# A change to a kernel

A Trainium2 kernel in Tile. Each change is traced through the code before it is run; then its result is given, and at the end why.

## The inputs

From the reference program:

~~~python
kernel_name = 'mk_decoder_preln_d2_seqx_r4_5f9f77'
~~~

The reference program's inputs, by name, type and shape:

~~~text
x: float32 [8, 112, 512]
ctx_2048: float32 [8, 375, 512]
mask_BxS2_ik0: int32 [8, 375]
mask_BxS2_bk0: bool [8, 375]
L0_attn_wq: float32 [512, 512]
L0_attn_bq: float32 [512]
L0_attn_wk: float32 [512, 512]
L0_attn_bk: float32 [512]
L0_attn_wv: float32 [512, 512]
L0_attn_bv: float32 [512]
L0_attn_wo: float32 [512, 512]
L0_attn_bo: float32 [512]
L0_xattn_Wq: float32 [512, 512]
L0_xattn_bq: float32 [512]
L0_xattn_Wk: float32 [512, 512]
L0_xattn_bk: float32 [512]
L0_xattn_Wv: float32 [512, 512]
L0_xattn_bv: float32 [512]
L0_xattn_Wo: float32 [512, 512]
L0_xattn_bo: float32 [512]
L0_xattn_ln_gamma: float32 [512]
L0_xattn_ln_beta: float32 [512]
L0_xattn_residual_scale: float32 []
L0_ffn_ln1_w: float32 [512]
L0_ffn_ln2_w: float32 [512]
L0_ffn_Wq: float32 [512, 4096]
L0_ffn_Wk: float32 [512, 512]
L0_ffn_Wv: float32 [512, 512]
L0_ffn_Wo: float32 [4096, 512]
L0_ffn_Wr: float32 [512, 32]
L0_ffn_expert_bias: float32 [32]
L0_ffn_Wg: float32 [32, 512, 256]
L0_ffn_Wu: float32 [32, 512, 256]
L0_ffn_Wd: float32 [32, 256, 512]
L0_ffn_Wsg: float32 [512, 256]
L0_ffn_Wsu: float32 [512, 256]
L0_ffn_Wsd: float32 [256, 512]
L1_attn_Wq: float32 [512, 512]
L1_attn_Wk: float32 [512, 512]
L1_attn_Wv: float32 [512, 512]
L1_attn_Wo: float32 [512, 512]
L1_attn_learnable_bias: float32 [32, 256]
L1_attn_softmax_offset: float32 [32]
L1_xattn_norm_w: float32 [512]
L1_xattn_wq: float32 [512, 512]
L1_xattn_wk: float32 [512, 512]
L1_xattn_wv: float32 [512, 512]
L1_xattn_wo: float32 [512, 512]
L1_xattn_wg: float32 [512, 512]
L1_ffn_w_gate: float32 [2048, 512]
L1_ffn_w_up: float32 [2048, 512]
L1_ffn_w_down: float32 [512, 2048]
~~~

## The kernel

This version passes the check below. Parts that the changes do not touch are left out, as marked.

~~~python
from contextlib import ExitStack, contextmanager
from functools import partial
from itertools import chain
import numpy as np
import concourse.bass as bass
import concourse.tile as tile
from concourse import mybir
from concourse._compat import with_exitstack
from concourse.masks import make_causal_mask, make_identity
FP = mybir.dt.float32
BF = mybir.dt.bfloat16
U8 = mybir.dt.uint8
# ... lines 13 to 15 left out
AX = mybir.AxisListType
PSUM = bass.MemoryType.PSUM
P = 128
B, S, D = 8, 112, 512
S2 = 375
NT = B * S
NTT = NT // P
HALF = NT // 2
HB = B // 2
KC = D // P
NKC = 3
KEYS = S2 // NKC
TAIL = 96
EARLY = S2 - TAIL
NEXP, NI, TOPK = 32, 256, 8
# ... lines 31 to 33 left out
NROWS = 4
SLOTS_MIN = 66
SLOTS = -(-NBLK // NWB) * NWB
NEG = -1.0e30
STRUCK = -3.0e38
LAG = 5
@with_exitstack
def decoder(ctx: ExitStack, tc: tile.TileContext, a, out: bass.AP):
# ... lines 42 to 58 left out
    V, A, G, T = (Engine(e) for e in (nc.vector, nc.scalar, nc.gpsimd, nc.tensor))
# ... lines 60 to 64 left out
    const = ctx.enter_context(tc.tile_pool(name="const", bufs=1))
    xp = ctx.enter_context(tc.tile_pool(name="xp", bufs=1))
    wp = ctx.enter_context(tc.tile_pool(name="wp", bufs=6))
    act = ctx.enter_context(tc.tile_pool(name="act", bufs=1))
    sm = ctx.enter_context(tc.tile_pool(name="sm", bufs=3))
    rowp = ctx.enter_context(tc.tile_pool(name="rowp", bufs=3))
    work = [None]
    ps = ctx.enter_context(tc.tile_pool(name="ps", bufs=2, space=PSUM))
    @contextmanager
    def phase(name, waits="pool"):
        with tc.tile_pool(name=name, bufs=1, reuse_waits=waits) as stay, tc.tile_pool(
# ... lines 76 to 79 left out
    bank = [ps.tile([P, 512], FP, tag=f"bank{i}", name=f"bank{i}", bufs=1) for i in range(8)]
# ... lines 81 to 86 left out
    def sc_ps():
        return bank[2 + turn("sc")]
    def tp_ps():
        return bank[4 + turn("tp")]
    def o_ps():
        return bank[6:]
# ... lines 93 to 117 left out
    bq0, bk0, bq1, bk1, ln1w, ln2w, normw = (cols[:, 4 * i : 4 * i + 4] for i in range(7))
# ... lines 119 to 124 left out
    ident = const.tile([P, P], FP, tag="ident", name="ident")
# ... lines 126 to 132 left out
    causal4 = causal.unsqueeze(1).to_broadcast([S, 4, S])
    def rsqrt(dst, src, *terms):
        for i, (gain, add) in enumerate(terms):
# ... lines 136 to 143 left out
        for i, (gain, add) in enumerate(terms):
# ... lines 145 to 147 left out
        for _ in range(3):
# ... lines 149 to 153 left out
    def row_scales(src, root=rsqrt, terms=(ONCE,)):
# ... lines 155 to 160 left out
    def normed(dst, src, mvr, scale=None):
        V.tensor_scalar(dst, src, mvr[:, 0:1], mvr[:, 2:3] if scale is None else scale,
                        ALU.subtract, ALU.mult)
    def transpose_tile(hT, src, t, weight=None):
        tp = tp_ps()
        for c in range(KC):
            T.transpose(tp[:, c * P : (c + 1) * P], src[:, c * P : (c + 1) * P], ident)
        dst = hT[:, :, t * P : (t + 1) * P]
        tpv = tp.rearrange("p (c q) -> p c q", c=KC)
        if weight is None:
            A.copy(dst, tpv)
        else:
            V.tensor_tensor(dst, tpv, weight.unsqueeze(2).to_broadcast([P, KC, P]), ALU.mult)
    def normed_rows(bufs=3):
        return rowp.tile([P, D], FP, tag="xn", name="xn", bufs=bufs)
    def layernorm_T(hT, root=rsqrt):
# ... lines 177 to 182 left out
        return act.tile([P, KC, NT], FP, tag="hT", name="hT")
    def matmul_k(dst, lhs, rhs, n=KC):
        for k in range(n):
            T.matmul(dst, lhs(k), rhs(k), start=(k == 0), stop=(k == n - 1))
    def project_T(hT, w, c, half):
        pp = mm_ps()
        matmul_k(
            pp[:, :HALF],
            lambda k: w[:, k, c * P : (c + 1) * P],
            lambda k: hT[:, k, half * HALF : (half + 1) * HALF],
        )
        return pp[:, :HALF]
    def project_T_all(dst, hT, w, bias=None):
        for half in range(2):
# ... lines 197 to 210 left out
    def value_tile(rows, nh, dh, tag, chunks=1):
# ... lines 212 to 214 left out
    def softmax_exp(s, mx):
        V.tensor_tensor(s, s, mx.unsqueeze(2).to_broadcast(list(s.shape)), ALU.subtract)
        A.activation(s, s, AF.Exp)
    def transpose_probs(s, tag):
        tp = tp_ps()
        for j in range(4):
            T.transpose(tp[:S, j * S : (j + 1) * S], s[:, j, :], ident[:S, :S])
        pT = work[0].tile([S, 4, S], FP, tag=tag, name=tag, bufs=3)
        A.copy(pT, tp[:S, : 4 * S].rearrange("p (j q) -> p j q", j=4))
        return pT
# ... lines 225 to 246 left out
    def project_rows(hT, w, t, n=KC):
        pp = mm_ps()
        matmul_k(pp, lambda k: hT[:, k, t * P : (t + 1) * P], lambda k: w[:, k, :], n)
        return pp
    def self_values(hT, w, b, va, nh, dh, bias=None):
        pp = mm_ps()
        matmul_k(pp[:S, :], lambda k: hT[:, k, b * S : (b + 1) * S], lambda k: w[:, k, :])
        src = pp[:S, :].rearrange("p (h e) -> p h e", e=dh)
# ... lines 255 to 262 left out
        for j, sc in enumerate(scores):
# ... lines 264 to 267 left out
            mx = sm.tile([S, 4], FP, tag="mx", name="mx")
# ... lines 269 to 281 left out
        pT = work[0].tile([n, KC, S], FP, tag="pTt", name="pTt", bufs=6)
# ... lines 283 to 293 left out
    def all_of(pieces):
        while True:
            try:
                next(pieces)
            except StopIteration as end:
                return end.value
    def l0_self_attention():
        wq, wk_, wv, wo = (load_w(a[n], n) for n in ("a0_wq", "a0_wk", "a0_wv", "a0_wo"))
        with phase("a0") as p0:
# ... lines 303 to 308 left out
            qT = p0.tile([P, KC, NT], FP, tag="qT", name="qT")
            kT = p0.tile([P, KC, NT], FP, tag="kT", name="kT")
            oT = p0.tile([P, KC, NT], FP, tag="oT", name="oT")
# ... lines 312 to 318 left out
            def project_out():
                for t in range(NTT):
                    while finished[0] * S < (t + 1) * P:
                        yield
                    V.tensor_tensor(x[t], x[t], project_rows(oT, wo, t), ALU.add)
                    yield
# ... lines 325 to 336 left out
            waiting = None
            for b in range(B):
# ... lines 339 to 343 left out
                if waiting is not None:
                    averages_of(oT, *waiting)
                    finished[0] = b
                next(beside)
                waiting = b, va, probs
            averages_of(oT, *waiting)
# ... lines 350 to 355 left out
        kT = work[0].tile([P, KC, S2], FP, tag="kTx", name="kTx", bufs=1)
# ... lines 357 to 388 left out
    def any_early():
        with tc.tile_pool(name="early", bufs=1) as tmp:
# ... lines 391 to 401 left out
        rows = tmp.tile([KEYS, 1], FP, tag="emr", name="emr")
        V.tensor_reduce(rows, mf.rearrange("p b k -> p (b k)"), AX.X, ALU.add)
        one = tmp.tile([KEYS, 1], FP, tag="emo", name="emo")
        G.memset(one, 1.0)
        pp = sc_ps()
# ... lines 407 to 409 left out
        m1 = tmp.tile([1, B, S2], U8, tag="em1", name="em1")
# ... lines 411 to 424 left out
        for half in range(2):
# ... lines 426 to 437 left out
    def l0_cross_attention(early, y):
        wq, wk_, wv, wo = (load_w(a[n], n) for n in ("c0_wq", "c0_wk", "c0_wv", "c0_wo"))
        with phase("c0") as p0:
            qT = p0.tile([P, KC, NT], FP, tag="qT", name="qT")
# ... lines 442 to 471 left out
            oT = p0.tile([P, KC, NT], FP, tag="oT", name="oT")
            project_T_all(qT, hT, wq, bq1)
            hT = new_hT()
            def project_out(t, bank, root):
                pp = bank()
                matmul_k(pp, lambda k: oT[:, k, t * P : (t + 1) * P], lambda k: wo[:, k, :])
                d = work[0].tile([P, D], FP, tag="d", name="d")
                V.scalar_tensor_tensor(d, pp, rs, bo, ALU.mult, ALU.add)
                mvr = row_scales(d, root)
                yield
                V.scalar_tensor_tensor(d, d, mvr[:, 0:1], gamma, ALU.subtract, ALU.mult)
                V.scalar_tensor_tensor(x[t], d, mvr[:, 2:3], x[t], ALU.mult, ALU.add)
                return (yield from block_norm(y, t, root))
# ... lines 485 to 489 left out
            LATE = 4
# ... lines 491 to 496 left out
                den = sm.tile([S, 16], FP, tag="den", name="den")
# ... lines 498 to 504 left out
            def from_last_keys(stay):
# ... lines 506 to 512 left out
                far = stay.tile([TAIL + 1, 4 * S], FP, tag="far", name="far")
# ... lines 514 to 535 left out
                def average(b, va):
                    for j in range(4):
                        pT = pTs[4 * (b % 2) + j]
                        for c in range(KC):
                            h = 4 * c + j
                            T.matmul(po[h // 8][:S, h % 8 * 33 : h % 8 * 33 + 33], pT[:, c, :],
                                     va[:, h, :], start=True, stop=True)
                    return b, outputs(po)
                waiting = turning = None
# ... lines 545 to 548 left out
                with in_order():
                    for b in range(B):
# ... lines 551 to 564 left out
                        if waiting is not None:
                            turning = average(*waiting)
                        go_on(b - 3)
                        waiting = b, va
                    turn_outputs(oT, *turning, tp_ps())
                    turning = average(*waiting)
# ... lines 571 to 573 left out
            def from_all_keys():
                mbias, mscale = mask_terms(a["c0_mask"], KEYS, B * NKC, "ma")
                for b in range(B):
                    kT, cT = context_keys(b, wk_, bk1)
                    qbd = queries_by_head(b)
                    va = context_values(cT, wv, bv)
                    po = o_ps()
                    pending = None
                    for c in range(KC):
                        pT = work[0].tile([KEYS, NKC, 4, S], FP, tag="pTx", name="pTx", bufs=1)
                        for kc in range(NKC):
                            i = b * NKC + kc
                            sc = sc_ps()
# ... lines 587 to 592 left out
                            A.activation(e, e, AF.Exp, bias=mbias[:, i : i + 1],
                                         scale=mscale[:, i : i + 1])
# ... lines 595 to 603 left out
            late = [(all_of(project_out(t, mm_ps, rsqrt)), t) for t in range(LATE, NTT)]
        return hT, late
    def by_early(early, name, last_keys, all_keys):
        n = nc.values_load(early[0:1, 0:1], min_val=0, max_val=B * S2)
        outer = work[0]
        with tc.If(n < 1) as no_early:
            with tc.tile_pool(name=f"{name}s", bufs=1) as stay, tc.tile_pool(name=f"{name}t", bufs=2) as w:
                work[0] = w
                last_keys(stay)
        with no_early.Else():
            with tc.tile_pool(name=f"{name}a", bufs=2) as w:
                work[0] = w
                all_keys()
        work[0] = outer
    far_keys = tc.dram_tile([P, KC, B, TAIL], FP, name="far_keys")
    far_values = tc.dram_tile([TAIL, B, D], FP, name="far_values")
    def last_contexts(pool, half):
        cT = pool.tile([P, HB, KC, TAIL], FP, tag=f"cTk{half}", name=f"cTk{half}")
        for i in range(HB):
            nc.sync.dma_start(cT[:, i], a["ctxT"][half * HB + i][:, :, EARLY:])
        return cT
    def last_keys(contexts, wk_):
        for half, cT in enumerate(contexts):
            bs = slice(half * HB, (half + 1) * HB)
            for c in range(KC):
                pp = mm_ps()
                matmul_k(pp[:, : HB * TAIL], lambda k: wk_[:, k, c * P : (c + 1) * P],
                         lambda k: cT[:, :, k, :])
                kT = normed_rows()
                A.copy(kT[:, : HB * TAIL], pp[:, : HB * TAIL])
                nc.sync.dma_start(far_keys[:, c, bs, :].rearrange("p b k -> p (b k)"),
                                  kT[:, : HB * TAIL])
    def last_values(b, cT, wv):
        pp = tp_ps()
        matmul_k(pp[:TAIL, :], lambda k: cT[:, k, :], lambda k: wv[:, k, :])
        yield
        va = normed_rows()
# ... lines 641 to 646 stand in the diff
        xn = normed_rows()
        normed(xn, x[t], mvr, mvr[:, 3:4])
        shift = sm.tile([P, 1], FP, tag="shift", name="shift", bufs=8)
        V.tensor_scalar(shift, mvr[:, 0:1], mvr[:, 2:3], -1.0, ALU.mult, ALU.mult)
        A.activation(y[t], x[t], AF.Identity, bias=shift, scale=mvr[:, 2:3])
        return xn
    def l0_block(yp, y, hT, late):
        weights = tc.dram_tile([NEXP * P, 3 * KC * NI], FP, name="weights")
        accs = [tc.dram_tile([NT + P, D], FP, name=f"acc{i}") for i in range(2)]
        constants = []
        l0_block_attention(y, hT, late, weights,
                           lambda: constants.extend(expert_constants(yp, accs)))
        l0_block_experts(yp, y, weights, accs, constants)
    def rope_halves(dst, pp):
        src = pp.rearrange("p (b q) -> p b q", q=S)
        d = dst.rearrange("p (b q) -> p b q", q=S)
        V.tensor_tensor(d, src, cos0.unsqueeze(1).to_broadcast([P, HB, S]), ALU.mult)
        qs = work[0].tile([P, HB, S], FP, tag="qs", name="qs")
        for lo, hi in ((0, 64), (64, 0)):
            V.tensor_tensor(
                qs[lo : lo + 64], src[hi : hi + 64],
                sin0[lo : lo + 64].unsqueeze(1).to_broadcast([64, HB, S]), ALU.mult,
            )
# ... lines 670 to 677 stand in the diff
            def project_queries(qT, wq, i):
# ... lines 679 to 740 stand in the diff
                if hg < 7:
# ... lines 742 to 763 stand in the diff
            c = sm.tile([P, 2], FP, tag="rms", name="rms", bufs=8)
            A.activation(sq, src[t], AF.Square, scale=D**-0.5, accum_out=c[:, 0:1])
            rsqrt(c[:, 1:2], c[:, 0:1], ONCE)
            xn = normed_rows()
            V.tensor_scalar_mul(xn, src[t], c[:, 1:2])
            nc.sync.dma_start(rows[t * P : (t + 1) * P, :D], xn)
            transpose_tile(hT, xn, t, weight)
    def expert_constants(pool, accs):
# ... lines 772 to 775 left out
        wgus = wp.tile([P, 2, KC, NI], FP, tag="w", name="wgus")
        wds = wp.tile([P, 2, D], FP, tag="w", name="wds")
# ... lines 778 to 780 left out
        zero = normed_rows()
# ... lines 782 to 785 left out
    def l0_block_experts(yp, y, weights, accs, constants):
        with phase("e0") as p0:
            wbuf = [p0.tile([P, 3, KC * NI], FP, tag=f"wb{i}", name=f"wb{i}") for i in range(NWB - 2)]
            sort = ExitStack()
            sp = sort.enter_context(tc.tile_pool(name="sort", bufs=1))
# ... lines 791 to 807 left out
            part = counted("part", P, 1, 0, 1, 1)
# ... lines 809 to 811 left out
            before = sp.tile([P, P], BF, tag="before", name="before")
            G.affine_select(out=before, in_=ones, compare_op=ALU.is_gt, fill=0.0, base=0,
                            pattern=[[1, P]], channel_multiplier=-1)
            upto = sp.tile([NEXP, NEXP], BF, tag="upto", name="upto")
            G.affine_select(out=upto, in_=ones[:NEXP, :NEXP], compare_op=ALU.is_ge, fill=0.0,
                            base=0, pattern=[[1, NEXP]], channel_multiplier=-1)
# ... lines 818 to 832 left out
            wbuf.append(yp.tile([P, 3, KC * NI], FP, tag="y", name="wby"))
# ... lines 834 to 862 left out
            def fill(n):
                for _ in range(n):
                    next(shared, None)
            def product():
                dst, pg, pu = products.pop(0)
                sg = sp.tile([P, HALF], FP, tag="sg", name="sg", bufs=2)
                A.activation(sg, pg, AF.Silu)
                V.tensor_tensor(dst, sg, pu, ALU.mult)
# ... lines 871 to 877 left out
                    top = sm.tile([P, 8], FP, tag="top", name="top")
# ... lines 879 to 896 left out
                more = sm.tile([NEXP, NTT], FP, tag="more", name="more")
# ... lines 898 to 908 left out
                total = p0.tile([P, 1], I32, tag="total", name="total")
# ... lines 910 to 915 left out
                block = sp.tile([P, SLOTS], FP, tag="block", name="block")
# ... lines 917 to 919 left out
                first = sp.tile([P, NEXP], FP, tag="first", name="first")
# ... lines 921 to 1004 left out
                tok = sp.tile([P, SLOTS], FP, tag="tok", name="tok")
# ... lines 1006 to 1015 left out
                wbuf.append(act.tile([P, 3, KC * NI], FP, tag="hT", name="wbh"))
# ... lines 1017 to 1023 left out
            def turned(i):
                h = rows[i % NROWS]
                tp = tp_ps()
                for c in range(KC):
                    T.transpose(tp[:, c * P : (c + 1) * P], h[:, c * P : (c + 1) * P], ident)
                hbT = work[0].tile([P, KC, P], FP, tag="hbT", name="hbT", bufs=4)
                V.tensor_tensor(
                    hbT, tp.rearrange("p (c q) -> p c q", c=KC),
                    ln2w.unsqueeze(2).to_broadcast([P, KC, P]), ALU.mult,
                )
                return i, hbT
# ... lines 1035 to 1080 left out
            late = sort.enter_context(tc.tile_pool(name="late", bufs=1, reuse_waits="tile"))
# ... lines 1082 to 1086 left out
            def rest(lo):
                with tc.If(blocks > lo):
# ... lines 1089 to 1095 left out
                    if hi < SLOTS:
                        rest(hi)
            rest(SLOTS_MIN)
            with in_order():
                last_keys(contexts, c1_wk)
            for t in range(NTT):
                nc.sync.dma_start(x[t], accs[0][t * P : (t + 1) * P, :])
            odd = yp.tile([P, NTT, D], FP, tag="y", name="odd")
            for t in range(NTT):
# ... lines 1105 to 1155 stand in the diff
        )
        with phase("a1", "tile") as p0:
            qT = p0.tile([P, KC, NT], FP, tag="qT", name="qT")
            rows = p0.tile([S, 32, S], FP, tag="oT", name="rows")
            dist = p0.tile([S, 32, S], FP, tag="dist", name="dist")
            flip = p0.tile([S, S], FP, tag="flip", name="flip")
            G.memset(flip, 0.0)
            G.affine_select(
                out=flip, in_=flip, compare_op=ALU.not_equal, fill=1.0, base=1 - S,
# ... lines 1165 to 1167 left out
            for i in range(4):
                nc.sync.dma_start(
                    rows[:, 8 * i : 8 * i + 8],
# ... lines 1171 to 1196 left out
            kT = p0.tile([P, KC, NT], FP, tag="kT", name="kT")
            oT = p0.tile([P, KC, NT], FP, tag="oT", name="oT")
# ... lines 1199 to 1223 left out
            def project_out(t):
                pp = one_mm_ps()
                matmul_k(pp, lambda k: oT[:, k, t * P : (t + 1) * P], lambda k: wo[:, k, :])
                yield
                V.tensor_tensor(x[t], x[t], pp, ALU.add)
                yield
# ... lines 1230 to 1267 left out
            def divide(n):
                if not 0 <= n < STEPS:
                    return
                den = sm.tile([S, 4, KC], FP, tag="den", name="den")
                for j, s in enumerate(probs[n]):
                    V.tensor_reduce(den[:, j, :], s, AX.X, ALU.add)
                V.tensor_tensor(den, den, sinks[n], ALU.add)
                rec = sm.tile([S, 4, KC], FP, tag="rec", name="rec")
                V.reciprocal(rec, den)
                for j, s in enumerate(probs[n]):
                    G.tensor_tensor(s, s, rec[:, j, :].unsqueeze(2).to_broadcast([S, KC, S]),
                                    ALU.mult)
# ... lines 1280 to 1285 left out
                pT = work[0].tile([S, KC, S], FP, tag="pT", name="pT", bufs=12)
# ... lines 1287 to 1298 left out
            def average(b):
                pTs, pv = turned.pop(b), tp_ps()
                for c in range(KC):
                    for i in range(2):
                        for j in range(4):
                            va = vas[b % 2][i][:, 4 * c + j].rearrange("p i e -> p (i e)")
                            T.matmul(pv[32 * j : 32 * j + 32, c * S : (c + 1) * S], va,
                                     pTs[4 * i + j][:, c, :], start=(i == 0), stop=(i == 1))
                yield
                A.copy(oT[:, :, b * S : (b + 1) * S],
                       pv[:, : KC * S].rearrange("p (c q) -> p c q", c=KC))
                yield
# ... lines 1311 to 1385 left out
    def l1_cross_attention(early, hT):
        wg, wq, wo = (load_w(a[n], n) for n in ("c1_wg", "c1_wq", "c1_wo"))
        with phase("c1", "tile") as p0:
# ... lines 1389 to 1391 left out
            qT = p0.tile([P, KC, NT], FP, tag="qT", name="qT")
# ... lines 1393 to 1400 left out
            oT = p0.tile([P, KC, NT], FP, tag="oT", name="oT")
# ... lines 1402 to 1413 left out
            def project_out(t):
                pp = project_rows(oT, wo, t)
                yield
                V.scalar_tensor_tensor(gate[t], gate[t], 1.0, pp, ALU.add, ALU.mult)
                V.scalar_tensor_tensor(x[t], gate[t], 0.5, x[t], ALU.mult, ALU.add)
                yield
# ... lines 1420 to 1423 left out
            LATE = 5
# ... lines 1425 to 1457 left out
                def divide(b):
                    den = sm.tile([S, 4, KC], FP, tag="den", name="den")
                    for j, s in enumerate(probs[b]):
                        V.tensor_reduce(den[:, j, :], s, AX.X, ALU.add)
                    rec = sm.tile([S, 4, KC], FP, tag="rec4", name="rec4")
                    V.reciprocal(rec, den)
                    for j, s in enumerate(probs[b]):
                        G.tensor_tensor(s, s, rec[:, j, :].unsqueeze(2).to_broadcast([S, KC, TAIL]),
                                        ALU.mult)
# ... lines 1467 to 1469 left out
                def average(b):
                    pv, pTs = tp_ps(), turned.pop(b)
                    for c in range(KC):
                        for j in range(4):
                            h = 4 * c + j
                            T.matmul(
                                pv[32 * j : 32 * j + 32, c * S : (c + 1) * S],
                                va[:, b, 32 * h : 32 * h + 32], pTs[j][:, c, :],
                                start=True, stop=True,
                            )
                    A.mul(oT[:, :, b * S : (b + 1) * S],
                          pv[:, : KC * S].rearrange("p (c q) -> p c q", c=KC), masks[b][1])
# ... lines 1482 to 1512 left out
            def from_all_keys():
                wk_, wv = load_w(a["c1_wk"], "c1_wk"), load_w(a["c1_wv"], "c1_wv")
# ... lines 1515 to 1518 left out
                for b in range(B):
                    tok = slice(b * S, (b + 1) * S)
                    kT, cT = context_keys(b, wk_, None)
                    va = context_values(cT, wv, None)
                    mbias, some = mask_of(b, 0, "mbias")
                    po = o_ps()
                    def probabilities(c):
                        s = work[0].tile([S, 4, S2], FP, tag="sx", name="sx", bufs=1)
                        for j in range(4):
                            rows = slice(32 * j, 32 * j + 32)
                            sc = sc_ps()
# ... lines 1530 to 1535 left out
                        mx = sm.tile([S, 4], FP, tag="mx", name="mx")
# ... lines 1537 to 1539 left out
                    def average(c, s):
                        pT = work[0].tile([KEYS, NKC, 4, S], FP, tag="pTx", name="pTx", bufs=1)
                        for kc in range(NKC):
                            tp = tp_ps()
                            for j in range(4):
                                T.transpose(
                                    tp[:KEYS, j * S : (j + 1) * S],
                                    s[:, j, kc * KEYS : (kc + 1) * KEYS], ident[:S, :S],
                                )
                            A.copy(pT[:, kc], tp[:KEYS, : 4 * S].rearrange("p (j q) -> p j q", j=4))
                        context_average(po, c, pT, va)
                    for c in range(KC):
                        average(*probabilities(c))
                    finish(b, po, some)
                for t in range(LATE):
                    all_of(project_out(t))
            by_early(early, "c1", from_last_keys, from_all_keys)
            for t in range(LATE, NTT):
                all_of(project_out(t))
    def l1_feed_forward():
        with phase("f1") as p0:
# ... lines 1561 to 1590 stand in the diff
                    def take_gate(m, half, pp, more):
                        g = gates[m, half] = gp.tile([P, HALF], FP, tag="g", name="g", bufs=7)
                        if more is not None:
                            V.tensor_tensor(g, pp, more, ALU.add)
                            pp = g
                        A.activation(g, pp, AF.Silu)
                    def take_up(m, half, pp, more):
                        d = dst[:, m, half * HALF : (half + 1) * HALF]
                        g = gates[m, half]
                        if more is None:
                            V.tensor_tensor(d, pp, g, ALU.mult)
                        else:
                            V.tensor_tensor(more, pp, more, ALU.add)
                            G.tensor_tensor(d, more, g, ALU.mult)
                    yield projected(wg, p, (bank[0], bank[1], bank[2]), take_gate)
                    yield projected(wu, p, (bank[3], bank[4], bank[5]), take_up)
# ... lines 1607 to 1620 left out
            with tc.tile_pool(name="down", bufs=1) as dp:
                columns = [wp.tile([P, 8, NI], FP, tag="w", name="colsum") if i < 2 else
# ... lines 1623 to 1627 left out
                po = bank[6]
# ... lines 1629 to 1631 left out
                def two_tiles(p):
                    top, bottom = rows_of(2 * p), rows_of(2 * p + 1)
                    rows = [dp.tile([P, 8, P], FP, tag=f"rowsum{i}", name="rowsum", bufs=2)
                            for i in range(4)]
                    row_sums(lambda i: rows[i], top, bottom, G)
                    copies = [dp.tile([P, NI], FP, tag=f"ucopy{i}", name="ucopy", bufs=2)
                              for i in range(3)]
                    def take(m, n, pp, more):
                        d = x[2 * p + m][:, n * NI : (n + 1) * NI]
                        if more is not None:
                            G.tensor_tensor(d, d, more, ALU.add)
                        V.tensor_tensor(d, d, pp, ALU.add)
# ... lines 1644 to 1652 left out
    with tc.tile_pool(name="y", bufs=1) as yp:
# ... lines 1654 to 1701 left out
    for n, src in (("wq", "Wq"), ("wk", "Wk"), ("wv", "Wv"), ("wo", "Wo")):
# ... lines 1703 to 1715 left out
    for n, src in (("wg", "Wg"), ("wu", "Wu"), ("wd", "Wd")):
# ... lines 1717 to 1725 left out
    for n, src in (("wg", "w_gate"), ("wu", "w_up")):
# ... lines 1727 to 1744 left out
~~~

## The check

Each version is built for the chip and then run in the instruction-level simulator with its race detector on. The run must end, and the outputs must be finite and agree with the reference within bounds. A version can fail by a data race, a semaphore race, a deadlock, NaN or inf, wrong values, a read of memory that it has not written, or a refusal by the build. The simulator fills memory that was never written with NaN and refuses most reads of bytes that still belong to an earlier tile. Tile gives a tile its slot at its first write; tiles of one tag take their slots in the order in which the code first writes them, while other ready work may be reordered; a deadlock over slots is found when the kernel is built.

## Change 1, to the kernel above

~~~diff
--- before.py
+++ after.py
@@ -641,6 +641,67 @@
         A.copy(va[:TAIL], pp[:TAIL, :])
         nc.sync.dma_start(far_values[:, b, :], va[:TAIL])
         yield
+    def row_sums(dst, top, bottom, eng):
+        eng.tensor_tensor(dst(0), bottom[0], bottom[1], ALU.add)
+        eng.tensor_tensor(dst(1), dst(0), top[0], ALU.subtract)
+        eng.tensor_tensor(dst(2), top[0], bottom[0], ALU.subtract)
+        eng.tensor_tensor(dst(3), top[1], dst(1), ALU.subtract)
+    def column_sums(dst, left, right, eng):
+        eng.tensor_tensor(dst(0), right[0], left[0], ALU.subtract)
+        eng.tensor_tensor(dst(1), right[1], dst(0), ALU.subtract)
+        eng.tensor_tensor(dst(2), right[1], right[0], ALU.subtract)
+        eng.tensor_tensor(dst(3), left[1], dst(1), ALU.subtract)
+    def seven_products(banks, n, terms, top, bottom, rows, left, right, columns, copies, take):
+        a, b, c = (bank[:, :n] for bank in banks)
+        def product(dst, lhs, rhs, first=False, part=None):
+            for k in range(terms) if part is None else part:
+                T.matmul(dst, lhs(k), rhs(k), start=first and k == 0, stop=k == terms - 1,
+                         skip_group_check=True)
+        def copied(i):
+            A.copy(copies[i], a)
+            return copies[i]
+        product(a, top[0], left[0], first=True)
+        m1 = copied(0)
+        yield
+        product(c, rows[0], columns[0], first=True)
+        yield
+        product(a, rows[1], columns[1])
+        u2 = copied(1)
+        yield
+        few = range(terms if terms < 4 else terms // 2)
+        product(b, top[1], left[1], first=True, part=few)
+        if terms < 4:
+            take(0, 0, b, m1)
+        yield
+        product(a, rows[2], columns[2])
+        u3 = copied(2)
+        yield
+        take(1, 1, c, u3)
+        if terms >= 4:
+            product(b, top[1], left[1], part=range(len(few), terms))
+            take(0, 0, b, m1)
+        product(a, bottom[1], columns[3])
+        take(1, 0, a, None)
+        yield
+        product(c, rows[3], right[1])
+        take(0, 1, c, u2)
+    def in_turn(products):
+        last = iter(())
+        for one in products:
+            next(one)
+            all_of(last)
+            for _ in range(4):
+                next(one)
+            last = one
+        all_of(last)
+    def of(block):
+        return lambda k: block[:, k, :]
+    def blocks_of(w, p):
+        return [[w[:, 2 * k : 2 * k + 2, (2 * p + m) * P : (2 * p + m + 1) * P] for k in range(2)]
+                for m in range(2)]
+    def halves_of(hT):
+        return [[hT[:, 2 * k : 2 * k + 2, half * HALF : (half + 1) * HALF] for k in range(2)]
+                for half in range(2)]
     def block_norm(y, t, root):
         mvr = row_scales(x[t], root, (ONCE, twice(1e-5)))
         yield
@@ -670,8 +731,14 @@
         G.tensor_tensor(d, d, qs, ALU.add)
     def l0_block_attention(y, hT, late, weights, prepare):
         wk_, wv = load_w(a["f0_wk"], "f0_wk"), load_w(a["f0_wv"], "f0_wv")
+        far_k = tc.dram_tile([2, P, NT], FP, name="far_k")
+        far_v = tc.dram_tile([S, B, 2 * P], FP, name="far_v")
+        far_x = tc.dram_tile([NT, D], FP, name="far_x")
         with phase("f0", "tile") as p0:
-            kT = p0.tile([P, 4, NT], FP, tag="kT", name="kT")
+            def new_keys():
+                return p0.tile([P, NT], FP, tag="kT", name="kT", bufs=2)
+            def new_values():
+                return p0.tile([S, B, P], FP, tag="v", name="v", bufs=2)
             def new_queries(hg):
                 qT = p0.tile([P, 4, NT], FP, tag="qT", name="qT", bufs=2)
                 return qT, load_w(a["f0_wq"][hg], "f0_wq")
@@ -679,62 +746,159 @@
                 half, j = i // 4, i % 4
                 rope_halves(qT[:, j, half * HALF : (half + 1) * HALF], project_T(hT, wq, j, half))
             qT, wq = new_queries(0)
-            v = p0.tile([S, B, D], FP, tag="v", name="v")
-            for half in range(2):
-                for g in range(4):
-                    rope_halves(kT[:, g, half * HALF : (half + 1) * HALF], project_T(hT, wk_, g, half))
-                for j in range(4):
-                    project_queries(qT, wq, 4 * half + j)
-                if half == 0:
-                    for xn, t in late:
-                        transpose_tile(hT, xn, t, ln1w)
+            keys, values = [None, None], [new_values(), new_values()]
+            for j in range(4):
+                project_queries(qT, wq, j)
+            for xn, t in late:
+                transpose_tile(hT, xn, t, ln1w)
+            for t in range(NTT):
+                nc.sync.dma_start(far_x[t * P : (t + 1) * P, :], x[t])
+            for g in (3, 2, 1, 0):
+                kT = new_keys()
+                for half in range(2):
+                    rope_halves(kT[:, half * HALF : (half + 1) * HALF], project_T(hT, wk_, g, half))
+                if g < 2:
+                    keys[g] = kT
+                else:
+                    nc.sync.dma_start(far_k[g - 2], kT)
+                project_queries(qT, wq, 7 - g)
             for b in range(B):
                 pp = mm_ps()
                 matmul_k(pp[:S, :], lambda k: hT[:, k, b * S : (b + 1) * S], lambda k: wv[:, k, :])
-                A.copy(v[:, b, :], pp[:S, :])
-            def probabilities(hg, qT, b):
-                sc = sc_ps()
+                for g in range(2):
+                    A.copy(values[g][:, b, :], pp[:S, g * P : (g + 1) * P])
+                far = normed_rows()
+                V.tensor_copy(far[:S, : 2 * P], pp[:S, 2 * P :])
+                nc.sync.dma_start(far_v[:, b, :], far[:S, : 2 * P])
+            left, right = halves_of(hT)
+            tokens = [[right[0][:, kk, :] for kk in range(2)]] + [
+                [x[2 * i + kk][:, :HALF] for kk in range(2)] for i in range(3)
+            ]
+            for kk in range(2):
+                t, (b00, b10), (b01, b11) = [one[kk] for one in tokens], *(
+                    [b[:, kk, :] for b in half] for half in (left, right))
+                V.tensor_tensor(t[2], b11, b01, ALU.subtract)
+                V.tensor_tensor(t[0], b01, b00, ALU.subtract)
+                V.tensor_tensor(t[1], b11, t[0], ALU.subtract)
+                V.tensor_tensor(t[3], b10, t[1], ALU.subtract)
+            turns_of = {"ac": 0}
+            def product_banks():
+                turns_of["ac"] += 1
+                i = 2 * (turns_of["ac"] % 2)
+                return bank[i], bank[4], bank[i + 1]
+            def query_products(qT, wq, p):
+                top, bottom = blocks_of(wq, p)
+                sums = p0.tile([P, 4, 2, P], FP, tag="qsum", name="qsum", bufs=2)
+                row_sums(lambda i: sums[:, i], top, bottom, G)
+                yield
+                copies = [normed_rows()[:, :HALF] for _ in range(3)]
+                def take(m, half, pp, more):
+                    if more is not None:
+                        V.tensor_tensor(more, pp, more, ALU.add)
+                        pp = more
+                    rope_halves(qT[:, 2 * p + m, half * HALF : (half + 1) * HALF], pp)
+                yield from seven_products(
+                    product_banks(), HALF, 2, [of(w) for w in top], [of(w) for w in bottom],
+                    [of(sums[:, i]) for i in range(4)], [of(h) for h in left],
+                    [of(h) for h in right], [lambda kk, t=t: t[kk] for t in tokens], copies, take,
+                )
+                yield
+            def output_sums(wo):
+                sums = wp.tile([P, 4, 2, NI], FP, tag="w", name="osum")
+                column_sums(lambda i: sums[:, i],
+                            *([wo[:, 2 * k : 2 * k + 2, n * NI : (n + 1) * NI] for k in range(2)]
+                              for n in range(2)), V)
+                return sums
+            def output_products(oT, wo, columns, p):
+                top, bottom = ([oT[:, 2 * k : 2 * k + 2, (2 * p + m) * P : (2 * p + m + 1) * P]
+                                for k in range(2)] for m in range(2))
+                sums = p0.tile([P, 4, 2, P], FP, tag="osums", name="osums", bufs=2)
+                row_sums(lambda i: sums[:, i], top, bottom, G)
+                yield
+                copies = [p0.tile([P, NI], FP, tag=f"oc{i}", name="oc", bufs=1) for i in range(3)]
+                def take(m, n, pp, more):
+                    d = y[2 * p + m][:, n * NI : (n + 1) * NI]
+                    if more is not None:
+                        G.tensor_tensor(d, d, more, ALU.add)
+                    V.tensor_tensor(d, d, pp, ALU.add)
+                yield from seven_products(
+                    product_banks(), NI, 2, [of(o) for o in top], [of(o) for o in bottom],
+                    [of(sums[:, i]) for i in range(4)],
+                    *([of(wo[:, 2 * k : 2 * k + 2, n * NI : (n + 1) * NI]) for k in range(2)]
+                      for n in range(2)),
+                    [of(columns[:, i]) for i in range(4)], copies, take,
+                )
+                yield
+            def last_output(oT, wo):
+                yield
+                t = NTT - 1
+                pp = product_banks()[1]
+                for k in range(KC):
+                    T.matmul(pp, oT[:, k, t * P : (t + 1) * P], wo[:, k, :],
+                             start=(k == 0), stop=(k == KC - 1))
+                    if k == KC - 1:
+                        V.tensor_tensor(y[t], y[t], pp, ALU.add)
+                    yield
+            def scores(hg, qT, b):
                 tok = slice(b * S, (b + 1) * S)
                 for j in range(4):
-                    T.matmul(
-                        sc[:S, j * S : (j + 1) * S], qT[:, j, tok], kT[:, hg // 2, tok],
-                        start=True, stop=True,
-                    )
+                    T.matmul(bank[5][:S, j * S : (j + 1) * S], qT[:, j, tok], keys[hg // 2 % 2][:, tok],
+                             start=True, stop=True)
                 s = work[0].tile([S, 4, S], FP, tag="s", name="s", bufs=4)
                 V.scalar_tensor_tensor(
-                    s, sc[:S, : 4 * S].rearrange("p (j q) -> p j q", j=4),
-                    128.0**-0.5, causal4, ALU.mult, ALU.add,
+                    s, bank[5][:S, : 4 * S].rearrange("p (j q) -> p j q", j=4),
+                    -(128.0**-0.5), causal4, ALU.mult, ALU.subtract,
                 )
-                mx = sm.tile([S, 4], FP, tag="mx", name="mx")
-                V.tensor_reduce(mx, s, AX.X, ALU.max)
-                softmax_exp(s, mx)
+                mn = sm.tile([S, 4], FP, tag="mx", name="mn")
+                V.tensor_reduce(mn, s, AX.X, ALU.min)
                 den = sm.tile([S, 4], FP, tag="den", name="den")
-                V.tensor_reduce(den, s, AX.X, ALU.add)
+                for j in range(4):
+                    A.activation(s[:, j, :], s[:, j, :], AF.Exp, bias=mn[:, j : j + 1], scale=-1.0,
+                                 accum_out=den[:, j : j + 1])
+                return s, den
+            def divide(s, den):
                 rec = sm.tile([S, 4], FP, tag="rec", name="rec")
                 V.reciprocal(rec, den)
                 G.tensor_tensor(s, s, rec.unsqueeze(2).to_broadcast([S, 4, S]), ALU.mult)
-                return s
-            outs = o_ps()
-            def average(hg, oT, b, s):
-                pT = transpose_probs(s, "pT")
-                po = outs[b % 2]
-                kv = hg // 2
-                T.matmul(
-                    po[:, : 4 * S], v[:, b, kv * P : (kv + 1) * P],
-                    pT.rearrange("p j q -> p (j q)"), start=True, stop=True,
-                )
+            def turned(s):
+                for j in range(4):
+                    T.transpose(bank[6][:S, j * S : (j + 1) * S], s[:, j, :], ident[:S, :S])
+                pT = work[0].tile([S, 4, S], FP, tag="pT", name="pT", bufs=2)
+                A.copy(pT, bank[6][:S, : 4 * S].rearrange("p (j q) -> p j q", j=4))
+                return pT
+            def average(hg, oT, b, pT):
+                po = bank[7]
+                T.matmul(po[:, : 4 * S], values[hg // 2 % 2][:, b, :],
+                         pT.rearrange("p j q -> p (j q)"), start=True, stop=True)
                 A.copy(
                     oT[:, :, b * S : (b + 1) * S], po[:, : 4 * S].rearrange("p (j q) -> p j q", j=4)
                 )
-            def project_out(oT, wo, t):
-                V.tensor_tensor(y[t], y[t], project_rows(oT, wo, t), ALU.add)
-            halves = [a[n].rearrange("e p k n -> (e p) (k n)") for n in ("e0_wg", "e0_wu", "e0_wd")]
+            experts = [a[n].rearrange("e p k n -> (e p) (k n)") for n in ("e0_wg", "e0_wu", "e0_wd")]
             def gather_weights(step, s):
                 r = slice(step * P // 2, (step + 1) * P // 2)
                 nc.sync.dma_start(weights[step * P // 2 : step * P // 2 + 1, :: KC * NI], s[:1, 0, :3])
-                for i, src in enumerate(halves):
+                for i, src in enumerate(experts):
                     nc.sync.dma_start(weights[r, i * KC * NI : (i + 1) * KC * NI], src[r, :])
-            waiting, finished = [], []
+            fills, ready, spent, averaged = [], [], [0], [0]
+            def make_ready():
+                for pieces, _, need in fills[:2]:
+                    if pieces not in ready and averaged[0] >= need:
+                        ready.append(pieces)
+                        next(pieces)
+            def add(pieces, cost, need=0):
+                fills.append((pieces, cost, need))
+                make_ready()
+            def fill(upto):
+                while fills and spent[0] < upto and fills[0][0] in ready:
+                    pieces, cost, _ = fills[0]
+                    try:
+                        next(pieces)
+                        spent[0] += cost
+                    except StopIteration:
+                        fills.pop(0)
+                        make_ready()
+            QUERY, OUTPUT = 150, 86
+            waiting, rest = [], None
             for hg in range(8):
                 wo = load_w(a["f0_wo"][hg], "f0_wo")
                 oT = p0.tile([P, 4, NT], FP, tag="oT", name="oT", bufs=2)
@@ -742,22 +906,53 @@
                     qT_next, wq = new_queries(hg + 1)
                 else:
                     prepare()
+                done = hg * B
+                if rest:
+                    add(output_products(*rest, 1), OUTPUT, done - 3)
+                if hg < 7:
+                    add(query_products(qT_next, wq, 0), QUERY)
+                if rest:
+                    add(output_products(*rest, 2), OUTPUT, done - 1)
+                    add(last_output(*rest[:2]), OUTPUT, done)
+                if hg < 7:
+                    add(query_products(qT_next, wq, 1), QUERY)
+                total = spent[0] + 2 * 7 * QUERY * (hg < 7) + (14 + 4) * OUTPUT * (hg > 0) + 7 * OUTPUT
+                each = (total - spent[0]) / (3 * B)
+                base = spent[0]
                 for b in range(B):
-                    waiting.append((hg, oT, b, probabilities(hg, qT, b)))
-                    gather_weights(hg * B + b, waiting[-1][3])
-                    if hg < 7:
-                        project_queries(qT_next, wq, b)
-                    if len(waiting) > 2:
-                        average(*waiting.pop(0))
-                    if b < NTT:
-                        finished.append((oT, wo, b))
-                    if len(finished) > LAG:
-                        project_out(*finished.pop(0))
-                qT = qT_next
+                    if b == 3 and hg in (2, 4):
+                        kv = hg // 2 + 1
+                        keys[kv % 2], values[kv % 2] = new_keys(), new_values()
+                        nc.sync.dma_start(keys[kv % 2], far_k[kv - 2])
+                        nc.sync.dma_start(values[kv % 2], far_v[:, :, (kv - 2) * P : (kv - 1) * P])
+                    s, den = scores(hg, qT, b)
+                    waiting.append((hg, oT, b, s))
+                    gather_weights(hg * B + b, s)
+                    fill(base + each * (3 * b + 1))
+                    one = waiting.pop(0) if len(waiting) > 2 else None
+                    if one:
+                        pT = turned(one[3])
+                    fill(base + each * (3 * b + 2))
+                    if one:
+                        average(*one[:3], pT)
+                        averaged[0] += 1
+                        make_ready()
+                    divide(s, den)
+                    if b == 4:
+                        columns = output_sums(wo)
+                    if b == 5:
+                        add(output_products(oT, wo, columns, 0), OUTPUT, done + 3)
+                    fill(base + each * (3 * b + 3))
+                qT, rest = qT_next, (oT, wo, columns)
             for one in waiting:
-                average(*one)
-            for one in finished:
-                project_out(*one)
+                fill(spent[0] + 200)
+                average(*one[:3], turned(one[3]))
+            add(output_products(*rest, 1), OUTPUT)
+            add(output_products(*rest, 2), OUTPUT)
+            add(last_output(*rest[:2]), OUTPUT)
+            fill(10**6)
+            for t in range(NTT):
+                nc.sync.dma_start(x[t], far_x[t * P : (t + 1) * P, :])
     def rmsnorm_rows_T(hT, rows, src, weight):
         for t in range(NTT):
             sq = sc_ps()
@@ -1105,51 +1300,6 @@
                 nc.sync.dma_start(odd[:, t, :], accs[1][t * P : (t + 1) * P, :])
                 V.tensor_tensor(x[t], x[t], odd[:, t, :], ALU.add)
             sort.close()
-    def row_sums(dst, top, bottom, eng):
-        eng.tensor_tensor(dst(0), bottom[0], bottom[1], ALU.add)
-        eng.tensor_tensor(dst(1), dst(0), top[0], ALU.subtract)
-        eng.tensor_tensor(dst(2), top[0], bottom[0], ALU.subtract)
-        eng.tensor_tensor(dst(3), top[1], dst(1), ALU.subtract)
-    def column_sums(dst, left, right, eng):
-        eng.tensor_tensor(dst(0), right[0], left[0], ALU.subtract)
-        eng.tensor_tensor(dst(1), right[1], dst(0), ALU.subtract)
-        eng.tensor_tensor(dst(2), right[1], right[0], ALU.subtract)
-        eng.tensor_tensor(dst(3), left[1], dst(1), ALU.subtract)
-    def seven_products(banks, n, terms, top, bottom, rows, left, right, columns, copies, take):
-        a, b, c = (bank[:, :n] for bank in banks)
-        def product(dst, lhs, rhs, first=False, part=None):
-            for k in range(terms) if part is None else part:
-                T.matmul(dst, lhs(k), rhs(k), start=first and k == 0, stop=k == terms - 1,
-                         skip_group_check=True)
-        def copied(i):
-            A.copy(copies[i], a)
-            return copies[i]
-        few = range(terms if terms < 4 else terms // 2)
-        product(a, top[0], left[0], first=True)
-        m1 = copied(0)
-        yield
-        product(c, rows[0], columns[0], first=True)
-        product(a, rows[1], columns[1])
-        u2 = copied(1)
-        product(b, top[1], left[1], first=True, part=few)
-        product(a, rows[2], columns[2])
-        u3 = copied(2)
-        yield
-        take(1, 1, c, u3)
-        product(b, top[1], left[1], part=range(len(few), terms))
-        take(0, 0, b, m1)
-        product(a, bottom[1], columns[3])
-        take(1, 0, a, None)
-        product(c, rows[3], right[1])
-        take(0, 1, c, u2)
-    def in_turn(products):
-        last = iter(())
-        for one in products:
-            next(one)
-            all_of(last)
-            next(one)
-            last = one
-        all_of(last)
     def l1_self_attention():
         wq, wk_, wv, wo, c1_wv = (
             load_w(a[n], n) for n in ("a1_wq", "a1_wk", "a1_wv", "a1_wo", "c1_wv")
@@ -1561,30 +1711,23 @@
             hT = new_hT()
             layernorm_T(hT)
             h = p0.tile([P, 16, NT], FP, tag="hid", name="hid")
-            def of_hT(k, half):
-                return lambda kk: hT[:, 2 * k + kk, half * HALF : (half + 1) * HALF]
-            def of(block):
-                return lambda kk: block[:, kk, :]
             with ExitStack() as pools:
                 gp = pools.enter_context(tc.tile_pool(name="gates", bufs=1))
                 tokens = [gp.tile([P, 2, HALF], FP, tag=f"tok{i}", name=f"tok{i}") for i in range(4)]
+                left, right = halves_of(hT)
                 for kk in range(2):
-                    column_sums(lambda i: tokens[i][:, kk, :],
-                                *([of_hT(k, half)(kk) for k in range(2)] for half in range(2)), V)
+                    column_sums(lambda i: tokens[i][:, kk, :], [b[:, kk, :] for b in left],
+                                [b[:, kk, :] for b in right], V)
                 def projected(w, p, banks, take):
-                    def block(m, k):
-                        c = (2 * p + m) * P
-                        return w[:, 2 * k : 2 * k + 2, c : c + P]
+                    top, bottom = blocks_of(w, p)
                     sums = gp.tile([P, 4, 2, P], FP, tag="sums", name="sums", bufs=3)
-                    row_sums(lambda i: sums[:, i], *([block(m, k) for k in range(2)] for m in range(2)),
-                             G)
+                    row_sums(lambda i: sums[:, i], top, bottom, G)
                     copies = [gp.tile([P, HALF], FP, tag=f"copy{i}", name="copy", bufs=2)
                               for i in range(3)]
                     return seven_products(
-                        banks, HALF, 2, *([of(block(m, k)) for k in range(2)] for m in range(2)),
-                        [of(sums[:, i]) for i in range(4)],
-                        *([of_hT(k, half) for k in range(2)] for half in range(2)),
-                        [of(t) for t in tokens], copies, take,
+                        banks, HALF, 2, [of(w) for w in top], [of(w) for w in bottom],
+                        [of(sums[:, i]) for i in range(4)], [of(h) for h in left],
+                        [of(h) for h in right], [of(t) for t in tokens], copies, take,
                     )
                 def gates_and_ups(wg, wu, p, dst):
                     gates = {}
~~~

### Trace

1. The hunks, in diff order.
 - `row_sums`, `column_sums`, `seven_products` and `in_turn` move up. `seven_products` now has six yields and an early `take(0, 0, b, m1)` for `terms < 4`. `of` moves up from f1; `blocks_of` and `halves_of` are new.
 - f0 storage: `kT` and `v` become two-slot tags, with spills to `far_k` and `far_v`. `x` is saved in `far_x` and used as scratch.
 - f0 products: `query_products` and `output_products` use banks 0–4, tags `qsum`, `osums`, `oc0..2`, `w` and `xn`.
 - f0 attention: scores use bank 5, transposes bank 6, averages bank 7. The softmax is negated.
 - The main loop runs a `fills` scheduler, and `x` is reloaded at the end.
 - f1 uses the shared helpers.

2. Does the early `take` break f1? With `terms` = 2, `few` is `range(2)`, so bank b is complete before `take(0, 0, b, m1)`. `in_turn` performs one `next`, drains the previous product, then four more, stopping after `u3` as the old second `next` did. Gate tiles are written (0,0), (1,1), (1,0), (0,1), and `take_up` consumes them in the same order. At `bufs=7`, four plus the following few fit. With eight terms `few` is 4 and the second half still runs with `range(4, 8)`.

3. Accumulation bits. `product(a, top[0], left[0], first=True)` clears bank a; later products in a have no start and add. b and c each start once, and all three are separate banks: (2,4,3), then (0,4,1). The Trainium skill's PSUM page says a start clears the whole bank for the written quadrants. No two open groups share a bank, because `fill` advances only `fills[0]` and `product_banks()` is called after the first yield. Scores, transposes and averages stay in 5, 6 and 7.

4. Token sums. `t[0]` is `right[0][:, kk, :]`, so b01 is overwritten. `t[2] = b11 - b01` is issued first; then `t[0] = b01 - b00`, `t[1] = b11 - t[0]`, `t[3] = b10 - t[1]`. These equal `column_sums`. The products read left[0], left[1], right[1] and the sums, never the old right[0]. Key, value and first-query projections reading old `hT` are all written earlier, and Tile tracks the write-after-read. Scratch is x[0]..x[5], 448 of 512 columns, after the `far_x` stores.

5. First queries and late tiles. `project_queries(qT, wq, 0..3)` reads tokens 0–447, tiles 0–3; tiles 4–6 are transposed next. Queries 4..7 follow through `7 - g` for g = 3,2,1,0. Every query of head group 0 is written.

6. Spilled keys. g=3 goes to `far_k[1]`, g=2 to `far_k[0]`; g=1 and g=0 take the two slots after those stores. At hg=2, b=3, kv=2 loads `far_k[0]` and columns 0–127 of `far_v`, which hold value columns 256–383. At hg=4, kv=3 gets the other half. Could an older value still be needed? The average lags by two, so hg=1, b=7 is averaged at hg=2, b=1. Key 0 was last read in hg=1, and slots come from a free pool, so its slot serves kv=2 without waiting on key 1.

7. Scheduler completeness: can hg+1 read an unfinished `qT`? Each query product has one priming yield and seven costed ones; an output product likewise; `last_output` has four costed. `total` adds 14·150, 18·86 (hg>0) and 7·86, exactly the queued work. The last fill reaches `total`; before the final step `spent` is 86 lower, so float rounding cannot skip it. Needs: after b, `averaged` is 8·hg+b−1. Output 1 needs done−3, output 2 done−1, the last done, all met by b=1. The current output 0 needs done+3 and is added at b=5 with done+4. The coverage is right: 256 tokens need 3 batches, 512 need 5, 768 need 7, 896 need 8.

8. Slots.
 - `w` has six. At hg=7, wo6, osum6, wo7, wgus, wds and osum7 make six. `osum` is 4·2·256·4 = 8192 bytes, equal to a [128,4,512] weight.
 - `xn` has three; one query product takes all three and the next starts only after it.
 - `oc` with one buffer is reused only by a later product.
 - `oT` h−1 is finished in group h, before h+1's first average.
 - `s` holds at most three waiting of four.

9. Softmax. s becomes −(c·score) − causal, its minimum is minus the maximum, and Exp with scale −1 and bias mn gives exp(score − max). `accum_out` gives the sum. `divide` comes two batches before `turned`. The marker DMA reads s undivided, but `gather_weights` overwrites those three elements afterwards with the real weights.

10. Space. kT and v fall by 7168 and 8192 bytes. qsum and osums add 8192 each and oc 3072. One pT buffer of 1792 goes. The growth is about 2304 bytes, and the total cannot be formed from the printed lines.

11. Operands of `rope_halves`. With `pp = more` the source is SBUF, and `src[hi : hi + 64]` starts at 64 while `sin0[lo : lo + 64]` starts at 0. Previously the source was PSUM. Is that refused or a hang? The Trainium skill's VectorE page describes a possible hang with a later, exposed instruction, and a refusal (NCC_IBIR297) in the vendor's back end. Tile admits such instructions and makes the later endangered ones wait, so the hang closes here. No printed line shows that the check's build runs the back end's comparison, so this stays a risk. Other new operands are ordinary: G touches only SBUF, and each V operation has at most one PSUM input.

12. End of phase. The last two averages precede the final adds, `fill(10**6)` empties the queue, and the reload restores x[0]..x[6].

13. Weighing. No ordering, slot or value fault follows from the printed lines. The riskiest new access is the SBUF source at partition 64 beside `sin0` at 0; Tile's wait for such pairs covers the hang, and a refusal is the main alternative. The riskiest reuse is `x` as scratch, closed by the `far_x` stores and reloads. The forecast is that the version passes.

Verdict before the run: it passes the check (chance of passing: 66 in 100).

### Result

The version passed the check.

## Why change 1 passed

A near version read memory that it had not written, or went out of bounds:

~~~text
RuntimeError: Attempt to read data for sbuf tensor oT_6740 (id: 1041) accessed memory that's potentially conflicting with
  - oT_5872 (line 904, id: 893)
~~~

From that version to this one:

~~~diff
--- before.py
+++ after.py
@@ -880,16 +880,16 @@
                 for i, src in enumerate(experts):
                     nc.sync.dma_start(weights[r, i * KC * NI : (i + 1) * KC * NI], src[r, :])
-            fills, ready, spent = [], [], [0]
+            fills, ready, spent, averaged = [], [], [0], [0]
             def make_ready():
-                for pieces, _ in fills[:2]:
-                    if pieces not in ready:
+                for pieces, _, need in fills[:2]:
+                    if pieces not in ready and averaged[0] >= need:
                         ready.append(pieces)
                         next(pieces)
-            def add(pieces, cost):
-                fills.append((pieces, cost))
+            def add(pieces, cost, need=0):
+                fills.append((pieces, cost, need))
                 make_ready()
             def fill(upto):
-                while fills and spent[0] < upto:
-                    pieces, cost = fills[0]
+                while fills and spent[0] < upto and fills[0][0] in ready:
+                    pieces, cost, _ = fills[0]
                     try:
                         next(pieces)
@@ -907,11 +907,12 @@
                 else:
                     prepare()
+                done = hg * B
                 if rest:
-                    add(output_products(*rest, 1), OUTPUT)
+                    add(output_products(*rest, 1), OUTPUT, done - 3)
                 if hg < 7:
                     add(query_products(qT_next, wq, 0), QUERY)
                 if rest:
-                    add(output_products(*rest, 2), OUTPUT)
-                    add(last_output(*rest[:2]), OUTPUT)
+                    add(output_products(*rest, 2), OUTPUT, done - 1)
+                    add(last_output(*rest[:2]), OUTPUT, done)
                 if hg < 7:
                     add(query_products(qT_next, wq, 1), QUERY)
@@ -935,9 +936,11 @@
                     if one:
                         average(*one[:3], pT)
+                        averaged[0] += 1
+                        make_ready()
                     divide(s, den)
                     if b == 4:
                         columns = output_sums(wo)
                     if b == 5:
-                        add(output_products(oT, wo, columns, 0), OUTPUT)
+                        add(output_products(oT, wo, columns, 0), OUTPUT, done + 3)
                     fill(base + each * (3 * b + 3))
                 qT, rest = qT_next, (oT, wo, columns)
~~~

The fragile place is priming: the first `next` on `output_products` runs `row_sums`, which reads two 128-token tiles of `oT`. `averaged[0] >= need` now holds it back. Tiles 4 and 5 end at token 768, so they need seven batches of 112; `done - 1` asks for exactly that.

The near version primed whatever stood in `fills[:2]`. With queries queued (`hg` 1 to 6), `query_products` stands between, and output 2 is primed at `b` = 1, with seven batches averaged. At `hg` = 7 there are no queries. Output 2 is second at the first `fill`, or already at its `add`, when the count is 54: six batches of group 6, 672 tokens. Tokens 672 to 767 are read before the code writes them.

The message fits: a read of `oT_6740` meets bytes of `oT_5872`, and the tag has `bufs=2`. That this pair is the tiles of groups 6 and 4 is likely; the message does not name groups. The rule is the check's, and the message shows it for this read: most reads of bytes that still belong to an earlier tile are refused. The count comes from the code.

Now output 2 is primed by `make_ready()` after the `b` = 0 average, at 55, and `fill` stops at an unready head.

The trace in hindsight. Step 7 decided it: it counted 256, 512, 768 and 896 tokens as 3, 5, 7 and 8 batches and matched each to its `need`. It did not single out `hg` = 7, where priming without the gate comes too early. One slip: "`averaged` is 8·hg+b−1" gives −1 at `hg` = 0, `b` = 0, where the count is 0; the formula holds from `b` = 1 on, and no conclusion rests on that case. The growth of 2304 bytes recounts correctly.

The result settles step 10's open space total and, for this check's build, step 11's refusal doubt. It says nothing of a chip: not run. Step 11 rested on Tile's described wait.

To carry over. When queued generators read a tile at their first `next`, count the batches written at the moment of priming, including the trip where the queue lacks the usual entries in between, here `hg` = 7 without queries.
